# A change to a kernel

A Trainium2 kernel in raw Bass. Each change is traced through the code before it is run; then its result is given, and at the end why.

## The inputs

From the reference program:

~~~python
kernel_name = 'mk_gnn_ffn_d4_gnn_r16_95bd05'
~~~

The reference program's inputs, by name, type and shape:

~~~text
x: float32 [3125, 256]
src: int32 [50000]
dst: int32 [50000]
edge_attr_256: float32 [50000, 256]
L0_gnn_W_lin: float32 [256, 256]
L0_gnn_b_lin: float32 [256]
L0_gnn_W_gat: float32 [256, 256]
L0_gnn_attn_l: float32 [8, 32]
L0_gnn_attn_r: float32 [8, 32]
L0_gnn_gat_bias: float32 [256]
L0_ffn_router_w: float32 [32, 256]
L0_ffn_router_b: float32 [32]
L0_ffn_W1: float32 [32, 256, 64]
L0_ffn_b1: float32 [32, 64]
L0_ffn_W2: float32 [32, 64, 256]
L0_ffn_b2: float32 [32, 256]
L1_gnn_W1: float32 [256, 256]
L1_gnn_b1: float32 [256]
L1_gnn_W2: float32 [256, 256]
L1_gnn_b2: float32 [256]
L1_gnn_W3: float32 [256, 256]
L1_gnn_b3: float32 [256]
L1_gnn_W4: float32 [8, 256]
L1_gnn_b4: float32 [8]
L1_gnn_W5: float32 [8, 256]
L1_gnn_b5: float32 [8]
L1_ffn_Wr: float32 [256, 8]
L1_ffn_br: float32 [8]
L1_ffn_W1: float32 [8, 256, 512]
L1_ffn_b1: float32 [8, 512]
L1_ffn_W2: float32 [8, 512, 256]
L1_ffn_b2: float32 [8, 256]
L1_ffn_gamma: float32 [256]
L1_ffn_beta: float32 [256]
L2_gnn_W1: float32 [4, 256, 512]
L2_gnn_b1: float32 [4, 512]
L2_gnn_bn1_gamma: float32 [4, 512]
L2_gnn_bn1_beta: float32 [4, 512]
L2_gnn_W2: float32 [4, 512, 256]
L2_gnn_b2: float32 [4, 256]
L2_gnn_bn2_gamma: float32 [4, 256]
L2_gnn_bn2_beta: float32 [4, 256]
L2_ffn_Wg: float32 [256, 8]
L2_ffn_bg: float32 [8]
L2_ffn_bias: float32 [8]
L2_ffn_W1: float32 [8, 256, 512]
L2_ffn_b1: float32 [8, 512]
L2_ffn_W2: float32 [8, 512, 256]
L2_ffn_b2: float32 [8, 256]
L3_gnn_W: float32 [256, 256]
L3_gnn_att_src: float32 [8, 32]
L3_gnn_att_dst: float32 [8, 32]
L3_gnn_bias: float32 [256]
L3_gnn_ln_gamma: float32 [256]
L3_gnn_ln_beta: float32 [256]
L3_ffn_attention_mask: float32 [8, 1, 1, 256]
L3_ffn_wr: float32 [256, 1]
L3_ffn_br: float32 [1]
L3_ffn_w1: float32 [256, 1024]
L3_ffn_b1: float32 [1024]
L3_ffn_w2: float32 [1024, 256]
L3_ffn_b2: float32 [256]
~~~

## The kernel

This version passes the check below. Parts that the changes do not touch are left out, as marked.

~~~python
from contextlib import ExitStack, contextmanager
import numpy as np
import concourse.bass as bass
from concourse import mybir
F32 = mybir.dt.float32
I32 = mybir.dt.int32
U32 = mybir.dt.uint32
BF16 = mybir.dt.bfloat16
ALU = mybir.AluOpType
ACT = mybir.ActivationFunctionType
AX = mybir.AxisListType
ENGINE = mybir.EngineType
N, E, D = 3125, 50000, 256
P = 125
T = N // P
EP = 128
CS = -(-E // EP)
KD = D // 128
H = 8
HD = D // H
QUAD = 4
RING = 64
# ... lines 23 to 25 left out
BANKS = 8
# ... lines 27 to 29 left out
RUN = RC * EP
# ... lines 31 to 33 left out
BC = RUN // BLOCKS
PAIR = 2 * P
TH = -(-T // 2)
EH = TH * H
WINDOW = 2 * 128 - H
EDGE_COLS = 512
GRP = 5
# ... lines 41 to 52 left out
    def __init__(self, steps, loads=()):
        self.steps, self.loads = steps, loads
class Steps:
    def __init__(self, eng, sem):
        self.eng, self.sem, self.n, self.i, self.per = eng, sem, 0, None, 0
    def mark(self, ins):
        ins.then_inc(self.sem, 1)
        self.n += 1
        return self.n
# ... lines 62 to 66 left out
    def then(self, ins):
        self.mark(ins)
        self.wait()
# ... lines 70 to 77 left out
def at(i, n):
    return bass.ds(i * n, n)
class Stage:
    def __init__(self, nc, g, name):
        self.nc, self.g, self.name, self.ctx, self.taken = nc, g, name, ExitStack(), []
    def __enter__(self):
        return self
    def __exit__(self, *a):
        if a[0] is None and self.taken:
            self.nc.all_engine_barrier(sems_to_clear=range(self.taken[0], self.taken[-1] + 1))
        self.ctx.close()
    def sb(self, name, shape, dt=F32):
        return self.ctx.enter_context(self.nc.sbuf_tensor(f"{self.name}_{name}", shape, dt))
    def ps(self, name, shape, dt=F32):
        return self.ctx.enter_context(self.nc.psum_tensor(f"{self.name}_{name}", shape, dt))
    def sem(self, name):
        number = self.g.first_sem + len(self.taken)
        self.taken.append(number)
        return self.ctx.enter_context(self.nc.semaphore(f"{self.name}_{name}", number))
    def sems(self, name, n):
        return [self.sem(f"{name}{i}") for i in range(n)]
    def gathers(self, n, count, first=0):
        numbers = range(first, first + n)
        got = [self.g.gather_sems[i] for i in numbers], [self.g.gathered[i] for i in numbers]
        for k, i in enumerate(numbers):
            self.g.gathered[i] += 16 * (count[k] if isinstance(count, list) else count)
        return got
    def dram(self, name, shape, dt=F32):
        return self.nc.dram_tensor(f"{self.name}_{name}", shape, dt, kind="Internal").ap()
    def block(self):
        return self.nc.Block()
# ... lines 109 to 163 left out
def over_tiles(ap):
    return ap.unsqueeze(1).to_broadcast([P, GRP, D])
def heads_of(values, i):
    return values[:, at(i, GRP), 0:D].rearrange("p t (h d) -> p t h d", h=H)
def over_heads(scales, i):
    return scales[:, at(i, GRP), :].unsqueeze(3).to_broadcast([P, GRP, H, HD])
# ... lines 170 to 172 left out
def prepare(nc, g, A):
    with Stage(nc, g, "prep") as st:
# ... lines 175 to 177 left out
        first = st.sb("first", [1, CS])
# ... lines 179 to 214 left out
        x_in, small_in, win_in, rows_in = st.sem("x_in"), st.sem("small_in"), st.sem("win_in"), st.gathers(4, 1)[0]
        tabs_out, tabs_in, made = st.sem("tabs_out"), st.sem("tabs_in"), st.sem("made")
        spread_first, summed, dv, steps_known = st.sem("spread_first"), st.sem("summed"), st.sem("dv"), st.sem("steps_known")
        node_in, node_set, chunks_known, last_in, zeroed = st.gathers(GRP, T // GRP, 8)[0], st.sem("node_set"), st.sem("chunks_known"), st.sem("last_in"), st.sem("zeroed")
        first_ready, past_ready, rows_ready, turned, wset = st.sem("first_ready"), st.sem("past_ready"), st.sem("rows_ready"), st.sem("turned"), st.sem("wset")
        with st.block() as block:
# ... lines 221 to 261 left out
            def _(pool):
# ... lines 263 to 282 left out
                for t in range(T):
                    pool.indirect_dma_start(out=chunk_dst[:, t, :], out_offset=None, in_=dst_c,
                                            in_offset=bass.IndirectOffsetOnAxis(ap=chunk_i[:, t:t + 1].bitcast(U32), axis=0),
                                            ).then_inc(node_in[t // GRP], 16)
                pool.wait_ge(steps_known, 1)
                for j in range(4):
                    pool.indirect_dma_start(
                        out=dst_rows[:, j, :], out_offset=None, in_=dst_c,
                        in_offset=bass.IndirectOffsetOnAxis(ap=ki[:, j:j + 1].bitcast(U32), axis=0),
# ... lines 292 to 422 left out
def sum_rows(nc, g, name, table, acc):
    with Stage(nc, g, name) as st:
        rows = st.sb("rows", [EP, RING, D])
        hot, part = hots(nc, g, st)
        landed, hot_ready, summed, added = (st.sem(n) for n in ("landed", "hot_ready", "summed", "added"))
        rows_in, before = ring_gathers(st)
# ... lines 429 to 447 left out
def gin(nc, g, A):
# ... lines 449 to 451 left out
    with Stage(nc, g, "gin") as st0:
        acc = st0.sb("acc", [P, T, D])
        table = st0.dram("table", (N, D))
# ... lines 455 to 491 left out
def gin_mlp(nc, g, A, layer, L, F1, acc, table):
    with Stage(nc, g, f"gin_mlp{layer}") as st:
# ... lines 494 to 498 left out
        bias, gamma, beta = (cols[:, n, :] for n in range(3))
# ... lines 500 to 513 left out
def gin_up(nc, g, A, layer, F1, acc, z1, cols, scale, shift):
    with Stage(nc, g, f"gin_up{layer}") as st:
# ... lines 516 to 527 left out
        with st.block() as block:
# ... lines 529 to 582 left out
            def _(act):
# ... lines 584 to 589 left out
                def put(i, h):
                    n = PARTS[h][1]
                    for f in range(F1):
                        act.wait_ge(z_done, (i * 2 + h) * F1 + (f + 1 + F1))
                        act.activation(z1f[:, nodes(i, h, f * N)], zp[f][:, 0:n * P], ACT.Identity,
                                       bias=cols[:, 0, f:f + 1]).then_inc(z_out, 1)
# ... lines 596 to 655 left out
def gin_back(nc, g, last, layer, F1, z2, scale, shift, acc, table):
    with Stage(nc, g, f"gin_back{layer}") as st:
        hid = st.sb("hid", [128, 2, KD, W])
        tp = [st.ps(f"tp{j}", [P, 512]) for j in range(GRP)]
        hid_ready, turned, put, table_out = (st.sem(n) for n in ("hid_ready", "turned", "put", "table_out"))
        z2f = z2[:].rearrange("p f n -> p (f n)")
        with st.block() as block:
# ... lines 663 to 694 left out
            def _(sp):
                if not last:
                    with sp.Fori(0, T // GRP) as i:
                        sp.wait_ge(put, i * GRP + 2 * GRP)
                        sp.dma_start(table.rearrange("(t p) d -> p t d", p=P)[:, at(i, GRP), :], acc[:, at(i, GRP), :]).then_inc(table_out, 16)
                    sp.wait_ge(table_out, 16 * (T // GRP))
def to_first_edges(pool, g, ready, by, values, done):
    for t in range(T):
        pool.wait_ge(ready, by * (t + 1))
        pool.indirect_dma_start(out=g.first_rows, out_offset=bass.IndirectOffsetOnAxis(ap=g.first_row[:, t:t + 1], axis=0),
                                in_=values[:, t, :], in_offset=None).then_inc(done, 16)
def edge_dst(nc, g, name, filled):
    with Stage(nc, g, name) as st0:
        gate = st0.sb("gate", [128, RUN + 1])
        with Stage(nc, g, f"{name}_put") as st:
# ... lines 710 to 712 left out
            firsts_in, block_ready, turned, put, gated = (st.sem(n) for n in ("firsts_in", "block_ready", "turned", "put", "gated"))
            by_run = firsts[:].rearrange("p (r c) h -> p c r h", r=RUNS)
            with st.block() as block:
                @block.sync
                def _(sp):
                    sp.dma_start(firsts[:], g.first_rows[0:EPAD, :].rearrange("(p c) h -> p c h", p=EP)).then_inc(firsts_in, 16)
# ... lines 719 to 726 left out
                def _(pe):
                    for c in range(RC):
                        pe.wait_ge(block_ready, c + 1)
                        if c >= 4:
                            pe.wait_ge(put, c - 3)
                        pe.transpose(tp[c % 4][:, 0:EP], block_in[:, c % 4, :], g.ident[0:EP, 0:EP]).then_inc(turned, 1)
                @block.vector
                def _(v):
                    v.tensor_scalar(gate[:], g.border[:], -1.0, 1.0, ALU.mult, ALU.add).then_inc(gated, 1)
                    for c in range(RC):
                        v.wait_ge(turned, c + 1)
                        v.tensor_copy(filled[:, c * EP:(c + 1) * EP], tp[c % 4][:, 0:EP]).then_inc(put, 1)
# ... lines 739 to 745 stand in the diff
        hot = st.sb("hot", [P, AHEAD, 2, BC])
# ... lines 747 to 754 stand in the diff
            @block.sync
            def _(sp):
                if extra is not None:
                    sp.dma_start(more[:], extra).then_inc(extra_in, 16)
                for n in range(UNITS_ALL // GROUP):
                    b, r = n // (RUNS // GROUP), n % (RUNS // GROUP) * GROUP
                    if n >= LOADS:
                        sp.wait_ge(picked, (n - LOADS + 1) * GROUP)
                    of_units = bass.AP(g.lookup.tensor, g.lookup.offset + (r * BLOCKS + b) * 2 * BC, [[0, P], [BLOCKS * 2 * BC, GROUP], [1, 2 * BC]])
# ... lines 764 to 774 stand in the diff
                    n, j = u // GROUP, u % GROUP
                    if j == 0:
                        v.wait_ge(places_in[n % LOADS], 16 * (n // LOADS) + 16)
                    if u >= AHEAD:
                        v.wait_ge(looked_up, u - AHEAD + 1)
                    for k in range(2):
                        v.tensor_scalar(hot[:, u % AHEAD, k, :], places[:, n % LOADS, j, 0, :], g.low_of[0:P, k:k + 1], None,
                                        ALU.is_equal).then_inc(hot_ready, 1)
                def pick_tiles(u):
                    n, j = u // GROUP, u % GROUP
                    v.wait_ge(looked_up, u + 1)
                    if u >= AHEAD:
                        v.wait_ge(added, u - AHEAD + 1)
                    v.scalar_tensor_tensor(pick[:, u % AHEAD, :], places[0:EH, n % LOADS, j, 1, :], g.high_of[0:EH, 0:1], found[u % AHEAD][:, 0:BC],
                                           ALU.is_equal, ALU.mult).then_inc(picked, 1)
                def put_block(b):
                    part = logit[:, b * BC:(b + 1) * BC]
                    v.wait_ge(added, (b + 1) * RUNS)
                    if extra is not None and b == 0:
                        v.wait_ge(mixed, 1)
                    v.tensor_tensor(part, part, joined[b % 2][:, 0:BC], ALU.add).then_inc(put, 1)
# ... lines 796 to 804 left out
                v.wait_ge(put, BLOCKS)
            @block.tensor
            def _(pe):
                def look_up(u):
                    pe.wait_ge(hot_ready, 2 * u + 2)
                    if u >= AHEAD:
                        pe.wait_ge(picked, u - AHEAD + 1)
# ... lines 812 to 826 left out
def segment_scans(nc, g, name, values, gate, op, out_f, out_b):
    inner, outer, empty = (ALU.add, ALU.max, -BIG) if op == "max" else (ALU.mult, ALU.add, 0.0)
    with Stage(nc, g, name) as st:
        gates = st.sb("gates", [128, 2])
        rows = st.sb("rows", [1, 4, 128])
# ... lines 832 to 835 left out
        dv, ends, turned, carried, spread_out = (st.sem(n) for n in ("dv", "ends", "turned", "carried", "spread_out"))
        first = st.sb("first", [128, RUN]) if out_b is None else None
# ... lines 838 to 885 left out
def edge_weights(nc, g, name, logit, weight, slope=None, mean=None, top=False):
    with Stage(nc, g, name) as st0:
# ... lines 888 to 904 left out
        def first(v, q):
# ... lines 906 to 929 left out
        with Stage(nc, g, f"{name}_turn") as st:
            tp = [st.ps(f"tp{j}", [EP, 512]) for j in range(4)]
            turned, put, dv = st.sem("turned"), st.sem("put"), st.sem("dv")
            blocks = [(x, n, c) for c in range(RC) for n, x in enumerate((logit, bwd) if top else (logit,))]
            wv = weight[:].rearrange("p (r c) w -> p c r w", r=RUNS)
            with st.block() as block:
                @block.tensor
                def _(pe):
                    for m, (x, n, c) in enumerate(blocks):
                        if m >= 4:
                            pe.wait_ge(put, m - 3)
                        pe.transpose(tp[m % 4][:, 0:128], x[:, c * EP:(c + 1) * EP], g.ident[:]).then_inc(turned, 1)
                @block.vector
                def _(v):
                    for m, (x, n, c) in enumerate(blocks):
                        v.wait_ge(turned, m + 1)
                        v.tensor_copy(wv[:, c, :, n * H:(n + 1) * H], tp[m % 4][:, 0:128].rearrange("p (r h) -> p r h", h=H)).then_inc(put, 1)
                    v.wait_ge(put, len(blocks))
                    if mean is not None:
# ... lines 949 to 966 stand in the diff
            own = st.ps("own", [128, 512])
            ef_in = st.sems("ef_in", SLOTS)
            projected, own_put, own_out = st.sem("projected"), st.sem("own_put"), st.sem("own_out")
            ef_v = feats_t.rearrange("(k p) e -> p k e", p=128)
        with st.block() as block:
            @block.scalar
            def _(act):
                def keep_own(b):
                    act.wait_ge(projected, SLOTS + (b + 1) * QUADS if b < LOOPS else SLOTS + LOOPS * QUADS + QUADS // 2)
                    n = EDGE_COLS if b < LOOPS else LAST
                    act.activation(kept_in[:, b * EDGE_COLS:b * EDGE_COLS + n], own[:, 0:n], ACT.Copy).then_inc(own_put, 1)
                put = 0
                for c in range(0, CS, QUAD):
                    n = min(QUAD, CS - c)
                    if edge is not None and c == (put + 1) * RING + 36:
                        keep_own(put)
                        put += 1
                    if c >= RING:
                        act.wait_ge(summed, c + n - 1 - RING + T)
                    act.activation(rows[:, c % RING:c % RING + n, D:], weight[:, c:c + n, :], ACT.Copy).then_inc(weight_ready, 1)
                if edge is not None:
                    for b in range(put, LOOPS + 1):
# ... lines 989 to 1007 stand in the diff
            def _(pe):
                def project(s, j):
                    q = j // QUAD
                    slot = q % SLOTS
# ... lines 1012 to 1014 left out
                    else:
                        pe.wait_ge(ef_in[slot], s * (16 * QUADS // SLOTS // RING) + 16 * (q // SLOTS + 1))
                        units = [(q, 0, EDGE_COLS)]
                    if q == 0:
                        pe.wait_ge(own_put, LOOPS if isinstance(s, int) else s // RING)
                    for r, lo, n in units:
                        for k in range(KD):
                            mm = pe.matmul(own[:, 0:n], g.edge_proj[:, k, (RUNS - 1 - r) * H:(RUNS - 1 - r) * H + 128], ef[:, slot, k, lo:lo + n],
                                           start=(r == 0 and k == 0), stop=(r == RUNS - 1 and k == KD - 1))
                    mm.then_inc(projected, 1)
                if edge is not None:
# ... lines 1026 to 1044 left out
def attention_in(nc, g, name, lin, w, att, feat, ends, table, el):
    with Stage(nc, g, name) as st:
# ... lines 1047 to 1063 left out
        (sent,), (before,) = st.gathers(1, T)
# ... lines 1065 to 1067 left out
        with st.block() as block:
# ... lines 1069 to 1149 left out
            def _(act):
# ... lines 1151 to 1160 left out
                def keep_feat(i, j):
                    t = i * GRP + j
                    act.wait_ge(prods, t * 2 + 2)
                    act.activation(ff[:, at(t, D)], fp[j % 2][:, 0:D], ACT.Copy).then_inc(f_out, 1)
# ... lines 1165 to 1168 left out
def gat(nc, g, A):
    norm_stats(nc, g, "gat_norm")
    with Stage(nc, g, "gat") as st0:
        table = st0.dram("table", (N, D))
        logit = st0.sb("logit", [128, RUN])
        el = st0.sb("el", [P, 2, EH])
        with Stage(nc, g, "gat_feat") as st:
            feat = st.sb("feat", [P, T, D])
            ends = st.sb("ends", [P, T, 2 * H])
# ... lines 1178 to 1188 stand in the diff
            z = st.sb("z", [P, GRP, D])
            b_in, dv = st.sem("b_in"), st.sem("dv")
            with st.block() as block:
                @block.sync
                def _(sp):
                    sp.dma_start(bias[:], spread(A["L0_gnn_gat_bias"])).then_inc(b_in, 16)
                @block.vector
                def _(v):
# ... lines 1197 to 1200 left out
                    with q.loop(T // GRP, 4) as i:
                        x = g.x[:, at(i, GRP), :]
                        q.then(v.tensor_tensor(z[:].rearrange("p t (h d) -> p t h d", h=H), heads_of(acc, i), over_heads(share, i), ALU.mult))
                        q.then(v.tensor_tensor(z[:], z[:], over_tiles(bias[:]), ALU.add))
                        q.then(v.scalar_tensor_tensor(z[:], z[:], 0.01, z[:], ALU.mult, ALU.max))
                        q.then(v.tensor_tensor(x, x, z[:], ALU.add))
def gat_loops(nc, g, A):
    norm_stats(nc, g, "loops_norm")
# ... lines 1209 to 1235 stand in the diff
                    act.activation(edge_scale[:], edge_scale[:], ACT.Exp).then_inc(exps, 1)
                    act.activation(own_scale[:], own_scale[:], ACT.Exp).then_inc(exps, 1)
                @block.vector
                def _(v):
                    q = Steps(v, dv)
                    q.then(v.tensor_tensor(own[:], ends[:, :, 0:H], ends[:, :, H:], ALU.add))
                    q.then(v.scalar_tensor_tensor(own[:], own[:], 0.2, own[:], ALU.mult, ALU.max))
                    q.then(v.tensor_scalar(den[:], acc[:, :, D:D + H], 0.0, -BIG, ALU.is_equal, ALU.mult))
                    q.then(v.tensor_tensor(edge_scale[:], acc[:, :, D + H:], den[:], ALU.add))
                    q.then(v.tensor_tensor(most[:], edge_scale[:], own[:], ALU.max))
                    q.mark(v.tensor_tensor(edge_scale[:], edge_scale[:], most[:], ALU.subtract))
                    q.then(v.tensor_tensor(own_scale[:], own[:], most[:], ALU.subtract))
                    v.sem_inc(before_exp, 1)
                    v.wait_ge(exps, 2)
                    q.then(v.tensor_tensor(den[:], acc[:, :, D:D + H], edge_scale[:], ALU.mult))
                    q.then(v.tensor_tensor(den[:], den[:], own_scale[:], ALU.add))
                    q.then(v.tensor_scalar(den[:], den[:], 1e-16, None, ALU.add))
                    q.then(v.reciprocal(den[:], den[:]))
# ... lines 1254 to 1265 stand in the diff
    with Stage(nc, g, name) as st:
        gb = st.sb("gb", [P, 2, D])
        z = st.sb("z", [P, GRP, D])
        c_in, dv = st.sem("c_in"), st.sem("dv")
        with st.block() as block:
# ... lines 1271 to 1275 left out
            def _(v):
                q = Steps(v, dv)
                v.wait_ge(c_in, 32)
                with q.loop(T // GRP, GRP + 3) as i:
                    x = g.x[:, at(i, GRP), :]
                    for j in range(GRP):
                        t = i * GRP + j
                        q.mark(v.tensor_scalar(z[:, j, :], values[:, bass.ds(t, 1), 0:D].rearrange("p t d -> p (t d)"), g.mean[:, bass.ds(t, 1)],
                                               g.rstd[:, bass.ds(t, 1)], ALU.subtract, ALU.mult))
                    q.wait()
# ... lines 1286 to 1299 stand in the diff
            @block.scalar
            def _(act):
                for c in range(0, CS, QUAD):
                    n = min(QUAD, CS - c)
                    if c >= RING:
                        act.wait_ge(summed, c + n - 1 - RING + T)
                    act.activation(rows[:, c % RING:c % RING + n, D], mean[:, c:c + n], ACT.Copy).then_inc(msg_ready, 1)
                    for k in range(c, c + n):
                        act.wait_ge(mixed, k + 1)
# ... lines 1309 to 1315 stand in the diff
                    n = min(QUAD, CS - c)
                    if c >= OWN:
                        sp.wait_ge(mixed, c + n - OWN)
                    sp.dma_start(own[:, c % OWN:c % OWN + n, :], feats_v[:, c:c + n, :]).then_inc(own_in[c % OWN // QUAD], 16)
            @block.vector
            def _(v):
                def step(s, j):
                    make_hot(v, g, hot, s, j, hot_ready)
                    n = chunks_in(s, j)
# ... lines 1325 to 1332 stand in the diff
            def _(pe):
                def quad(s, j):
                    for k, slot in enumerate(load_steps(nc, ENGINE.PE, g.slot_of, s + j, QUAD, RING - 1), j):
                        pe.wait_ge(hot_ready, s + (k + 1))
                        pe.wait_ge(added, s + (k + 1))
                        if isinstance(s, int):
                            c = min(s + k, CS - 1)
                            pe.wait_ge(msg_ready, c + 1 + c // QUAD + 1)
                        else:
                            pe.wait_ge(msg_ready, s * (QUAD + 1) // QUAD + (k + 1 + k // QUAD + 1))
                        pe.matmul(part[k % BANKS][:, 0:D + 1], hot[:, k % BANKS, :], rows[:, bass.ds(slot, 1), :].rearrange("p a d -> p (a d)"),
                                  start=True, stop=True).then_inc(summed, 1)
                for_quads(pe, quad)
def edge_gat(nc, g, A):
    norm_stats(nc, g, "edge_norm")
# ... lines 1348 to 1354 stand in the diff
            el = st1.sb("el", [P, 2, EH])
# ... lines 1356 to 1365 stand in the diff
        w1 = st.sb("w1", [128, KD, D])
        w4 = st.sb("w4", [128, KD, H])
        b1 = st.sb("b1", [128, KD])
        b45 = st.sb("b45", [1, 2 * H])
# ... lines 1370 to 1373 left out
        rows = st.sb("rows", [P, T, D])
# ... lines 1375 to 1381 left out
        (sent,), (before,) = st.gathers(1, T)
        xf = g.x[:].rearrange("p t d -> p (t d)")
        with st.block() as block:
            @block.sync
            def _(sp):
# ... lines 1387 to 1393 left out
                with sp.Fori(0, T // GRP) as i:
                    sp.wait_ge(kept, i * GRP + 2 * GRP)
                    sp.dma_start(tv[:, at(i, GRP), :], rows[:, at(i, GRP), :]).then_inc(out, 16)
                sp.wait_ge(out, 16 * (T // GRP))
                sp.wait_ge(sent, before + 16 * T)
# ... lines 1399 to 1402 left out
            def _(v):
# ... lines 1404 to 1418 left out
                def put(i, j):
# ... lines 1420 to 1550 left out
def nodes_turned(nc, g, name, x_t, heads, head_out, width, bias=None):
    with Stage(nc, g, name) as st:
# ... lines 1553 to 1560 left out
        with st.block() as block:
# ... lines 1562 to 1567 left out
            def _(v):
# ... lines 1569 to 1576 left out
                def put(i, j):
# ... lines 1578 to 1614 left out
def ffn(nc, g, name, x_t, w1, b1, w2, FB, func, tools, finish):
    with Stage(nc, g, name) as st:
# ... lines 1617 to 1619 left out
        hid_done, hid_ready, taken, put, dv = (st.sem(n) for n in ("hid_done", "hid_ready", "taken", "put", "dv"))
# ... lines 1621 to 1672 left out
def gate_rows(nc, g, name, rows, heads, logit, width, bias, weights):
    with Stage(nc, g, name) as st:
# ... lines 1675 to 1682 left out
        with st.block() as block:
# ... lines 1684 to 1692 left out
            def _(v):
# ... lines 1694 to 1703 left out
                def put(i, j):
# ... lines 1705 to 1782 left out
def seats(nc, g, name, mask, seat, expert_of, experts, top):
    TE = T * experts
    with Stage(nc, g, name) as st:
        both = st.sb("both", [P, TE])
        pid = st.sb("pid", [P, 1])
        before = st.sb("before", [P, P])
# ... lines 1789 to 1796 left out
        ends = st.sb("ends", [P, experts])
# ... lines 1798 to 1807 left out
        with st.block() as block:
# ... lines 1809 to 1816 left out
            def _(pe):
                pe.wait_ge(made, 4)
                pe.wait_ge(ready, 1)
                for n in range(banks):
                    cols = slice(n * 512, min(TE, n * 512 + 512))
                    width = cols.stop - cols.start
# ... lines 1823 to 1864 left out
def moe(nc, g, name, heads, bias, w1, b1_col, w2, b2, experts, hidden, top, relu):
    HM = min(hidden, 128)
    FB = hidden // HM
    assert top * T + experts * (P - 1) // P <= SEAT_TILES
    norm_stats(nc, g, f"{name}_norm")
    with Stage(nc, g, name) as st:
# ... lines 1871 to 1878 left out
        with Stage(nc, g, f"{name}_gate") as st1:
            rows = st1.sb("rows", [P, T, D])
            logit = st1.sb("logit", [P, T, experts])
# ... lines 1882 to 1903 left out
def expert_tiles(nc, g, name, expert_of, w1s, b1s, w2s, b2s, results, experts, hidden, HM, FB):
    BT = BODY_TILES
    with Stage(nc, g, name) as st:
        rows = st.sb("rows", [P, BT, D])
# ... lines 1908 to 1914 left out
        rows_in, y_out = st.sems("rows_in", BT), st.sems("y_out", BT)
# ... lines 1916 to 1920 left out
        with st.block() as block:
# ... lines 1922 to 1952 left out
            def _(act):
                act.sem_inc(turn_ready, BT)
                act.sem_inc(hid_ready, 3)
                with act.Fori(0, SEAT_BODIES) as i:
# ... lines 1957 to 1961 left out
                    for j, e in enumerate(es):
                        act.wait_ge(y_done, i * BT + max(j - 1, 0))
                        for f in range(FB):
                            act.wait_ge(hid_done, i * (BT * FB) + (j * FB + f + 1 + BT * FB))
                            act.activation(hid[:, BANK_OF[j], f, :], hp[(j * FB + f) % 3][:, 0:P], ACT.Relu,
                                           bias=b1s[:, bass.ds(e * FB + f, 1)]).then_inc(hid_ready, 1)
            @block.tensor
            def _(pe):
                pe.sem_inc(hid_done, BT * FB)
                with pe.Fori(0, SEAT_BODIES) as i:
# ... lines 1972 to 1978 left out
                    def first(j):
# ... lines 1980 to 1997 left out
def seats_back(nc, g, name, seat, share, results, top, relu):
    PLACES = 8
    with Stage(nc, g, name) as st:
        rows = st.sb("rows", [P, PLACES, D])
        added = st.sem("added")
        order = [(t, n) for t in range(T) for n in range(top)]
        rows_in, before = st.gathers(PLACES, [len(order[j::PLACES]) for j in range(PLACES)])
        with st.block() as block:
            @block.gpsimd
            def _(pool):
                for m, (t, n) in enumerate(order):
                    if m >= PLACES:
                        pool.wait_ge(added, m - PLACES + 1)
                    pool.indirect_dma_start(out=rows[:, m % PLACES, :], out_offset=None, in_=results,
                                            in_offset=bass.IndirectOffsetOnAxis(ap=seat[:, n, t:t + 1], axis=0)).then_inc(rows_in[m % PLACES], 16)
# ... lines 2013 to 2029 left out
def moe_all(nc, g, A):
# ... lines 2031 to 2034 left out
    with Stage(nc, g, "all") as st0:
# ... lines 2036 to 2042 left out
        with Stage(nc, g, "all_route") as st:
# ... lines 2044 to 2046 left out
            mean = st.sb("mean", [128, KD])
# ... lines 2048 to 2060 left out
            sp_ = st.ps("sp", [128, 512])
# ... lines 2062 to 2162 left out
def ffn_top(nc, g, A):
    HID = A["L3_ffn_w1"].shape[1]
    FB = HID // 128
    KEEP = int(0.5 * N) - 1
    norm_stats(nc, g, "top_norm")
    with Stage(nc, g, "top") as st0:
# ... lines 2169 to 2174 left out
        weight = st0.sb("weight", [P, T, 1])
# ... lines 2176 to 2178 left out
        before = st0.sb("before", [P, P])
# ... lines 2180 to 2182 left out
            rows = st.sb("rows", [T, P])
# ... lines 2184 to 2219 left out
        def finish(v, q, tools, t, result):
            q.wait()
            q.mark(v.tensor_tensor(y[:, t, :], result, b2s[:], ALU.add))
            w, own = weight[:, t, :], slice(t * P, t * P + P)
# ... lines 2224 to 2228 left out
        with Stage(nc, g, "top_out") as st:
# ... lines 2230 to 2232 left out
            with st.block() as block:
                @block.vector
                def _(v):
# ... lines 2236 to 2238 left out
                    q.then(v.scalar_tensor_tensor(coef[:], count[:, 0, :], float(KEEP), weight[:, :, 0], ALU.is_lt, ALU.mult))
                    with q.loop(T // GRP, 2 * GRP + 1) as i:
                        for j in range(GRP):
                            t = i * GRP + j
                            q.mark(v.tensor_scalar(n[:, j, :], g.x[:, bass.ds(t, 1), :].rearrange("p t d -> p (t d)"), g.mean[:, bass.ds(t, 1)],
# ... lines 2244 to 2250 left out
                        x = g.x[:, at(i, GRP), :]
                        q.then(v.tensor_tensor(x, x, n[:], ALU.add))
def chunks_by(s, j):
    return min(s + j, CS - 1) + 1 if isinstance(s, int) else s + (j + 1)
def chunks_in(s, j):
    if not isinstance(s, int):
        return QUAD
# ... lines 2258 to 2265 stand in the diff
                                in_offset=bass.IndirectOffsetOnAxis(ap=g.src_e[:, c:c + 1], axis=0),
                                ).then_inc(rows_in[c % RING // QUAD], 16)
def wait_for_rows(eng, rows_in, before, s, j):
    sem = j % RING // QUAD
    eng.wait_ge(rows_in[sem], (s + j // RING * RING) * (16 * QUAD // RING) + (before[sem] + 16 * chunks_in(s, j)))
# ... lines 2271 to 2279 stand in the diff
    for k, t in enumerate(load_steps(nc, ENGINE.DVE, g.tile_of, s + j, QUAD, T - 1), j):
        v.wait_ge(summed, s + (k + 1))
        v.wait_ge(added, s + (k + held))
        tile = accf[:, at(t, width)]
        v.tensor_tensor(tile, tile, part[k % held][:, 0:width], ALU.add).then_inc(added, 1)
def multiply_steps(nc, pe, g, hot, part, rows, width, hot_ready, added, ready, summed, then=None):
    def quad(s, j):
        for k, slot in enumerate(load_steps(nc, ENGINE.PE, g.slot_of, s + j, QUAD, RING - 1), j):
            pe.wait_ge(hot_ready, s + (k + 1))
            pe.wait_ge(added, s + (k + 1))
            pe.wait_ge(ready, chunks_by(s, k))
            pe.matmul(part[k % len(part)][:, 0:width], hot[:, k % BANKS, :], rows[:, bass.ds(slot, 1), 0:width].rearrange("p a d -> p (a d)"),
                      start=True, stop=True).then_inc(summed, 1)
# ... lines 2293 to 2308 left out
def keep_source_ends(v, ready, count, ends, el, kept):
    v.wait_ge(ready, count)
    by_tile = el[:].rearrange("p k (t h) -> p k t h", h=H)
    v.memset(by_tile[:, 1, T // 2:, :], 0.0).then_inc(kept, 1)
# ... lines 2313 to 2318 stand in the diff
        g.first_sem = min(nc.free_semaphores)
        g.gather_sems = [ctx.enter_context(nc.semaphore(f"gathered{i}", max(nc.free_semaphores))) for i in range(32)]
        g.gathered = [0] * 32
        g.weights_in = ctx.enter_context(nc.semaphore("weights_in", max(nc.free_semaphores)))
        g.weights_due = 0
        def sb(name, shape, dt=F32):
            return ctx.enter_context(nc.sbuf_tensor(name, shape, dt))
        g.x = sb("x", [P, T, D])
        g.ident = sb("ident", [128, 128])
        g.iota = sb("iota", [128, 128])
        g.ones = sb("ones", [128, 1])
        g.src_e = sb("src_e", [EP, C], U32)
        g.place_s = sb("place_s", [EP, S])
# ... lines 2332 to 2342 left out
        g.edge_own = nc.dram_tensor("edge_own", (128, RUN), F32, kind="Internal").ap()
        g.first_rows = nc.dram_tensor("first_rows", (EPAD + N, H), F32, kind="Internal").ap()
        g.seats = nc.dram_tensor("seats", (SEATS, D), F32, kind="Internal").ap()
        g.mean = sb("mean", [P, T])
# ... lines 2347 to 2372 left out
    rows = [np.concatenate(take([f"L2_gnn_{m}1{n}", f"L2_gnn_{m}2{n}"]), 2) for m, n in (("b", ""), ("bn", "_gamma"), ("bn", "_beta"))]
# ... lines 2374 to 2378 left out
    for n, rows in (("L0_ffn_b1", 64), ("L2_ffn_b1", 128), ("L3_ffn_b1", 128)):
# ... lines 2380 to 2389 left out
    A = {n: nc.dram_tensor(n + "_in", v.shape, mybir.dt.from_np(v.dtype), kind="ExternalInput").ap()
         for n, v in arrays.items()}
# ... lines 2392 to 2395 left out
~~~

## The check

Each version is built for the chip and then run in the instruction-level simulator with its race detector on. The run must end, and the outputs must be finite and agree with the reference within bounds. A version can fail by a data race, a semaphore race, a deadlock, NaN or inf, wrong values, a read of memory that it has not written, or a refusal by the build. The simulator fills memory that was never written with NaN and refuses most reads of bytes that still belong to an earlier tile.

## Change 1, to the kernel above

~~~diff
--- before.py
+++ after.py
@@ -739,7 +739,7 @@
                     v.wait_ge(gated, 1)
                     v.wait_ge(put, RC)
         segment_scans(nc, g, f"{name}_fill", filled, gate, "add", filled, None)
-def edge_logits(nc, g, name, el, logit, clear, extra=None):
+def edge_logits(nc, g, name, el, logit, table, ring, extra=None):
     UNITS_ALL, AHEAD, GROUP, LOADS = BLOCKS * RUNS, 3, 4, 3
     with Stage(nc, g, name) as st:
         places = st.sb("places", [P, LOADS, GROUP, 2, BC], BF16)
@@ -747,8 +747,8 @@
         pick = st.sb("pick", [EH, AHEAD, BC])
         found = [st.ps(f"found{j}", [EH, 512]) for j in range(AHEAD)]
         joined = [st.ps(f"joined{j}", [128, 512]) for j in range(2)]
-        hot_ready, looked_up, picked, added, put, cleared, mixed, extra_in = (
-            st.sem(n) for n in ("hot_ready", "looked_up", "picked", "added", "put", "cleared", "mixed", "extra_in"))
+        hot_ready, looked_up, picked, added, put, mixed, extra_in = (
+            st.sem(n) for n in ("hot_ready", "looked_up", "picked", "added", "put", "mixed", "extra_in"))
         places_in = st.sems("places_in", LOADS)
         more = st.sb("more", [128, RUN]) if extra is not None else None
         with st.block() as block:
@@ -764,11 +764,10 @@
                     sp.dma_start(places[:, n % LOADS, :, :, :].rearrange("p a n c -> p a (n c)"), of_units).then_inc(places_in[n % LOADS], 16)
             @block.gpsimd
             def _(pool):
-                pool.memset(clear[:], 0.0).then_inc(cleared, 1)
                 if extra is not None:
                     pool.wait_ge(extra_in, 16)
                     pool.tensor_tensor(logit[:], logit[:], more[:], ALU.add).then_inc(mixed, 1)
-                pool.wait_ge(cleared, 1)
+                gather_first(pool, g, table, ring)
             @block.vector
             def _(v):
                 def make_hots(u):
@@ -949,18 +948,18 @@
                         q = Steps(v, dv)
                         q.then(v.tensor_reduce(mean[:], weight[:], AX.X, ALU.add))
                         q.then(v.tensor_scalar(mean[:], mean[:], 1.0 / H, None, ALU.mult))
-def sum_heads(nc, g, name, table, weight, acc, edge=None):
+def sum_heads(nc, g, name, table, ring, weight, acc, edge=None):
     WH = weight.shape[2]
     PARTS_HELD = BANKS // 2 if edge is not None else BANKS
     SLOTS, LAST = 4, RUN - LOOPS * EDGE_COLS
     QUADS = RING // QUAD
     with Stage(nc, g, name) as st:
-        rows = st.sb("rows", [EP, RING, D + WH])
+        rows, rows_in, before = ring.rows, ring.rows_in, ring.before
         hot = st.sb("hot", [EP, BANKS, P])
         part = [st.ps(f"part{j}", [P, 512]) for j in range(PARTS_HELD)]
         hot_ready, weight_ready, msg_ready, summed, added = (
             st.sem(n) for n in ("hot_ready", "weight_ready", "msg_ready", "summed", "added"))
-        rows_in, before = ring_gathers(st)
+        cleared = st.sem("cleared")
         if edge is not None:
             feats_t, result, kept_in = edge
             ef = st.sb("ef", [128, SLOTS, KD, EDGE_COLS])
@@ -989,19 +988,22 @@
                         keep_own(b)
             @block.gpsimd
             def _(pool):
-                gather_chunks(pool, g, table, rows, rows_in, summed)
+                gather_chunks(pool, g, table, rows, rows_in, summed, RING)
             @block.vector
             def _(v):
-                by_head = "p (h d) -> p h d"
+                by_head = "p c (h d) -> p c h d"
                 def step(s, j):
                     make_hot(v, g, hot, s, j, hot_ready)
                     n = chunks_in(s, j)
                     if n:
                         v.wait_ge(weight_ready, chunks_by(s, j + n - 1) // QUAD if n == QUAD and not isinstance(s, int) else -(-chunks_by(s, j + n - 1) // QUAD))
                         wait_for_rows(v, rows_in, before, s, j)
-                    for k in range(j % RING, j % RING + n):
-                        msg = rows[:, k, 0:D].rearrange(by_head, h=H)
-                        v.tensor_tensor(msg, msg, rows[:, k, D:D + H].unsqueeze(2).to_broadcast([EP, H, HD]), ALU.mult).then_inc(msg_ready, 1)
+                    if n:
+                        k = j % RING
+                        msg = rows[:, k:k + n, 0:D].rearrange(by_head, h=H)
+                        v.tensor_tensor(msg, msg, rows[:, k:k + n, D:D + H].unsqueeze(3).to_broadcast([EP, n, H, HD]), ALU.mult).then_inc(msg_ready, n)
+                v.memset(acc[:], 0.0).then_inc(cleared, 1)
+                v.wait_ge(cleared, 1)
                 v.sem_inc(added, PARTS_HELD)
                 for_quads_ahead(v, step, lambda s, j: add_parts(nc, v, g, acc, part, D + WH, s, j, summed, added))
             @block.tensor
@@ -1178,11 +1180,12 @@
             attention_in(nc, g, "gat_in", (A["L0_gnn_W_lin"], A["L0_gnn_b_lin"]), A["L0_gnn_W_gat"],
                          [a.rearrange("h d -> (h d)") for a in (A["L0_gnn_attn_l"], A["L0_gnn_attn_r"])], feat, ends, table, el)
             edge_dst(nc, g, "gat_dst", logit)
+        ring = Ring(nc, g, st0, "ring", D + H)
+        edge_logits(nc, g, "gat_logits", el, logit, table, ring)
         weight = st0.sb("weight", [EP, C, H])
+        edge_weights(nc, g, "gat_weights", logit, weight, slope=0.2)
         acc = st0.sb("acc", [P, T, D + H])
-        edge_logits(nc, g, "gat_logits", el, logit, acc)
-        edge_weights(nc, g, "gat_weights", logit, weight, slope=0.2)
-        sum_heads(nc, g, "gat_sum", table, weight, acc, (A["edge_attr_t"], g.edge_own, logit))
+        sum_heads(nc, g, "gat_sum", table, ring, weight, acc, (A["edge_attr_t"], g.edge_own, logit))
         with Stage(nc, g, "gat_out") as st:
             bias = st.sb("bias", [P, D])
             share = st.sb("share", [P, T, H])
@@ -1209,27 +1212,33 @@
     with Stage(nc, g, "loops") as st0:
         table = st0.dram("table", (N, D))
         el = st0.sb("el", [P, 2, EH])
-        feat = st0.sb("feat", [P, T, D])
         ends = st0.sb("ends", [P, T, 2 * H])
-        attention_in(nc, g, "loops_in", None, A["L3_gnn_W"],
-                     [a.rearrange("h d -> (h d)") for a in (A["L3_gnn_att_src"], A["L3_gnn_att_dst"])], feat, ends, table, el)
+        with Stage(nc, g, "loops_feat") as st:
+            feat = st.sb("feat", [P, T, D])
+            attention_in(nc, g, "loops_in", None, A["L3_gnn_W"],
+                         [a.rearrange("h d -> (h d)") for a in (A["L3_gnn_att_src"], A["L3_gnn_att_dst"])], feat, ends, table, el)
+        ring = Ring(nc, g, st0, "ring", D + 2 * H)
         weight = st0.sb("weight", [EP, C, 2 * H])
-        acc = st0.sb("acc", [P, T, D + 2 * H])
         with Stage(nc, g, "loops_soft") as st:
             logit = st.sb("logit", [128, RUN])
             edge_dst(nc, g, "loops_dst", logit)
-            edge_logits(nc, g, "loops_logits", el, logit, acc)
+            edge_logits(nc, g, "loops_logits", el, logit, table, ring)
             edge_weights(nc, g, "loops_weights", logit, weight, slope=0.2, top=True)
-        sum_heads(nc, g, "loops_sum", table, weight, acc)
+        acc = st0.sb("acc", [P, T, D + 2 * H])
+        sum_heads(nc, g, "loops_sum", table, ring, weight, acc)
         with Stage(nc, g, "loops_join") as st:
+            feat = st.sb("feat", [P, T, D])
+            feat_in = st.sem("feat_in")
             own, most, edge_scale, own_scale, den = (st.sb(n, [P, T, H]) for n in ("own", "most", "edge_scale", "own_scale", "den"))
             bias = st.sb("bias", [P, D])
-            z = st.sb("z", [P, 2, GRP, D])
+            z = st.sb("z", [P, GRP, D])
             b_in, dv, before_exp, exps = st.sem("b_in"), st.sem("dv"), st.sem("before_exp"), st.sem("exps")
             with st.block() as block:
                 @block.sync
                 def _(sp):
                     sp.dma_start(bias[:], spread(A["L3_gnn_bias"])).then_inc(b_in, 16)
+                    for t in range(0, T, GRP):
+                        sp.dma_start(feat[:, t:t + GRP, :], table.rearrange("(t p) d -> p t d", p=P)[:, t:t + GRP, :]).then_inc(feat_in, 16)
                 @block.scalar
                 def _(act):
                     act.wait_ge(before_exp, 1)
@@ -1254,12 +1263,12 @@
                     q.mark(v.tensor_tensor(edge_scale[:], edge_scale[:], den[:], ALU.mult))
                     q.then(v.tensor_tensor(own_scale[:], own_scale[:], den[:], ALU.mult))
                     v.wait_ge(b_in, 16)
+                    v.wait_ge(feat_in, 16 * (T // GRP))
                     with q.loop(T // GRP, 4) as i:
-                        by_head = [z[:, n, :, :].rearrange("p t (h d) -> p t h d", h=H) for n in range(2)]
-                        q.mark(v.tensor_tensor(by_head[0], heads_of(acc, i), over_heads(edge_scale, i), ALU.mult))
-                        q.then(v.tensor_tensor(by_head[1], heads_of(feat, i), over_heads(own_scale, i), ALU.mult))
-                        q.then(v.tensor_tensor(z[:, 0, :, :], z[:, 0, :, :], z[:, 1, :, :], ALU.add))
-                        q.then(v.tensor_tensor(acc[:, at(i, GRP), 0:D], z[:, 0, :, :], over_tiles(bias[:]), ALU.add))
+                        q.mark(v.tensor_tensor(z[:].rearrange("p t (h d) -> p t h d", h=H), heads_of(acc, i), over_heads(edge_scale, i), ALU.mult))
+                        q.then(v.tensor_tensor(heads_of(feat, i), heads_of(feat, i), over_heads(own_scale, i), ALU.mult))
+                        q.then(v.tensor_tensor(z[:], z[:], feat[:, at(i, GRP), :], ALU.add))
+                        q.then(v.tensor_tensor(acc[:, at(i, GRP), 0:D], z[:], over_tiles(bias[:]), ALU.add))
         norm_stats(nc, g, "loops_out_norm", acc)
         add_normed(nc, g, "loops_out", acc, A["L3_gnn_ln_gamma"], A["L3_gnn_ln_beta"])
 def add_normed(nc, g, name, values, gamma, beta):
@@ -1286,14 +1295,14 @@
                     q.then(v.tensor_tensor(z[:], z[:], over_tiles(gb[:, 0, :]), ALU.mult))
                     q.then(v.tensor_tensor(z[:], z[:], over_tiles(gb[:, 1, :]), ALU.add))
                     q.then(v.tensor_tensor(x, x, z[:], ALU.add))
-def sum_edges(nc, g, name, table, feats, mean, acc):
+def sum_edges(nc, g, name, table, ring, feats, mean, acc):
     with Stage(nc, g, name) as st:
-        rows = st.sb("rows", [EP, RING, D + 1])
+        rows, rows_in, before = ring.rows, ring.rows_in, ring.before
         own = st.sb("own", [EP, RING // 2, D])
         hot, part = hots(nc, g, st)
         hot_ready, mixed, msg_ready, summed, added = (st.sem(n) for n in ("hot_ready", "mixed", "msg_ready", "summed", "added"))
         own_in = st.sems("own_in", RING // 2 // QUAD)
-        rows_in, before = ring_gathers(st)
+        cleared = st.sem("cleared")
         feats_v = feats.rearrange("(c p) d -> p c d", p=EP)
         OWN = RING // 2
         with st.block() as block:
@@ -1309,7 +1318,7 @@
                         act.activation(rows[:, k % RING, 0:D], rows[:, k % RING, 0:D], ACT.Copy, scale=mean[:, k:k + 1]).then_inc(msg_ready, 1)
             @block.gpsimd
             def _(pool):
-                gather_chunks(pool, g, table, rows, rows_in, summed)
+                gather_chunks(pool, g, table, rows, rows_in, summed, RING)
             @block.sync
             def _(sp):
                 for c in range(0, CS, QUAD):
@@ -1325,8 +1334,11 @@
                     if n:
                         wait_for_rows(v, rows_in, before, s, j)
                         v.wait_ge(own_in[j % OWN // QUAD], s * 16 // OWN + (16 * (j // OWN) + 16))
-                    for k in range(j % RING, j % RING + n):
-                        v.tensor_tensor(rows[:, k, 0:D], rows[:, k, 0:D], own[:, k % OWN, :], ALU.add).then_inc(mixed, 1)
+                    if n:
+                        k = j % RING
+                        v.tensor_tensor(rows[:, k:k + n, 0:D], rows[:, k:k + n, 0:D], own[:, k % OWN:k % OWN + n, :], ALU.add).then_inc(mixed, n)
+                v.memset(acc[:], 0.0).then_inc(cleared, 1)
+                v.wait_ge(cleared, 1)
                 v.sem_inc(added, BANKS)
                 for_quads_ahead(v, step, lambda s, j: add_parts(nc, v, g, acc, part, D + 1, s, j, summed, added))
             @block.tensor
@@ -1348,7 +1360,7 @@
     with Stage(nc, g, "edge") as st0:
         table = st0.dram("table", (N, D))
         mean = st0.sb("mean", [EP, C])
-        acc = st0.sb("acc", [P, T, D + 1])
+        ring = Ring(nc, g, st0, "ring", D + 1)
         with Stage(nc, g, "edge_soft") as st1:
             proj = st1.sb("proj", [128, KD, 2 * H])
             ends = st1.sb("ends", [P, T, 2 * H])
@@ -1356,10 +1368,11 @@
             logit = st1.sb("logit", [128, RUN])
             edge_in(nc, g, A, proj, ends, table, el)
             edge_dst(nc, g, "edge_dst", logit)
-            edge_logits(nc, g, "edge_logits", el, logit, acc, g.edge_own)
+            edge_logits(nc, g, "edge_logits", el, logit, table, ring, g.edge_own)
             weight = st1.sb("weight", [EP, C, H])
             edge_weights(nc, g, "edge_weights", logit, weight, mean=mean)
-        sum_edges(nc, g, "edge_sum", table, A["edge_attr_256"], mean, acc)
+        acc = st0.sb("acc", [P, T, D + 1])
+        sum_edges(nc, g, "edge_sum", table, ring, A["edge_attr_256"], mean, acc)
         edge_out(nc, g, A, acc)
 def edge_in(nc, g, A, proj, ends, table, el):
     with Stage(nc, g, "edge_in") as st:
@@ -2258,8 +2271,8 @@
     return max(0, min(QUAD, CS - (s + j)))
 def ring_gathers(st):
     return st.gathers(RING // QUAD, [sum(min(QUAD, CS - c) for c in range(n * QUAD, CS, RING)) for n in range(RING // QUAD)])
-def gather_chunks(pool, g, table, rows, rows_in, summed):
-    for c in range(CS):
+def gather_chunks(pool, g, table, rows, rows_in, summed, first=0):
+    for c in range(first, CS):
         if c >= RING and c % QUAD == 0:
             pool.wait_ge(summed, min(c + QUAD - 1, CS - 1) - RING + T)
         pool.indirect_dma_start(out=rows[:, c % RING, 0:D], out_offset=None, in_=table,
@@ -2271,9 +2284,9 @@
 def hots(nc, g, st):
     return st.sb("hot", [EP, BANKS, P]), [st.ps(f"part{j}", [P, 512]) for j in range(BANKS)]
 def make_hot(v, g, hot, s, j, hot_ready):
-    for k in range(j, j + QUAD):
-        v.tensor_scalar(hot[:, k % BANKS, :], g.iota[0:EP, 0:P], g.place_s[:, bass.ds(s + k, 1)], None,
-                        ALU.is_equal).then_inc(hot_ready, 1)
+    k = j % BANKS
+    v.tensor_tensor(hot[:, k:k + QUAD, :], g.iota[0:EP, 0:P].unsqueeze(1).to_broadcast([EP, QUAD, P]),
+                    g.place_s[:, bass.ds(s + j, QUAD)].unsqueeze(2).to_broadcast([EP, QUAD, P]), ALU.is_equal).then_inc(hot_ready, QUAD)
 def add_parts(nc, v, g, acc, part, width, s, j, summed, added):
     held = len(part)
     accf = acc[:].rearrange("p t w -> p (t w)")
@@ -2313,6 +2326,16 @@
     v.tensor_copy(by_tile[:, 0, :, :], ends[:, 0:T:2, 0:H]).then_inc(kept, 1)
     v.tensor_copy(by_tile[:, 1, 0:T // 2, :], ends[:, 1:T:2, 0:H]).then_inc(kept, 1)
     v.wait_ge(kept, 3)
+class Ring:
+    def __init__(self, nc, g, st, name, width):
+        self.rows = st.sb(f"{name}_rows", [EP, RING, width])
+        self.rows_in, self.before = ring_gathers(st)
+        self.width = width
+def gather_first(pool, g, table, ring):
+    for c in range(RING):
+        pool.indirect_dma_start(out=ring.rows[:, c, 0:D], out_offset=None, in_=table,
+                                in_offset=bass.IndirectOffsetOnAxis(ap=g.src_e[:, c:c + 1], axis=0),
+                                ).then_inc(ring.rows_in[c // QUAD], 16)
 def build(nc, A, out, layers):
     with ExitStack() as ctx:
         g = Core()
~~~

### Trace

1. The hunks in order.
- `edge_logits`: takes `table, ring` instead of `clear`; drops semaphore `cleared` and the Pool memset; adds `gather_first(pool, g, table, ring)`.
- `sum_heads`: `rows, rows_in, before` come from `ring`; `gather_chunks` starts at `RING`; per-chunk multiplies become one per quad with `msg_ready` +n; Vector now clears `acc`, with a new `cleared`.
- `gat`, `gat_loops`: `Ring` is made after `attention_in`; `acc` is allocated later; `feat` is reloaded from `table` under `feat_in`; `z` loses a dimension.
- `sum_edges`: the same ring, and quad-wide adds with `mixed` +n.
- `edge_gat`: `ring = Ring(...)` stands where `acc` stood, before `edge_in`.
- `make_hot`: one `tensor_tensor` per quad. New: `Ring`, `gather_first`, and `first=` in `gather_chunks`.

2. Clearing `acc`. Does anything use it before the memset? Its only users in `sum_heads` are `add_parts` on Vector, and `v.wait_ge(cleared, 1)` comes before `for_quads_ahead`. Tensor waits `added`, which `v.sem_inc(added, PARTS_HELD)` raises only later. In `edge_logits` the removed Pool wait guarded only the removed memset. Closed.

3. `make_hot`. For j = 0, 4, 8 the value `k = j % BANKS` is 0, 4, 0, so `hot[:, k:k+4, :]` stays inside 8 slots. The inputs are `iota` broadcast to [128, 4, 125] and `place_s` columns s+j to s+j+3, the same columns that the four old instructions read. `hot_ready` rises by 4 per quad, and Tensor waits `s + (k + 1)`; a wait for 1 to 4 is met when the whole quad has landed. All operands are F32 in SBUF at partition 0. Legal and ordered.

4. The quad multiply. With j = 64, k = 0: `rows[:, 0:4, 0:D]` is viewed as [128, 4, 8, 32] and the weights are broadcast along the last dimension. `over_heads` in `gat_out` already gives a `tensor_tensor` that three-free-dimension shape. At the tail CS = ceil(50000/128) = 391, so the quad at 388 has n = 3, `msg_ready` +3, total 391. In `sum_edges`, `own[:, k % OWN:k % OWN + n]` with k a multiple of 4 and OWN = 32 does not cross the end. `mixed` advances by n, while its readers wait `k + 1` and `c + n - OWN`. The counts agree.

5. The first gathers. `gather_first` issues chunks 0 to 63, each adding 16 to `rows_in[c // QUAD]`. `gather_chunks` resumes at 64. Semaphore 0 therefore gets chunks 0–3, 64–67, …, 384–387: seven groups of four, 28 chunks, 448. `ring_gathers` counts the same: `min(4, 391 - 384)` is 4, so 28. Chunk c writes columns 0:D, while in `sum_heads` ScalarE writes D onward; these are disjoint. Are rows read before landing? `wait_for_rows` still demands `before[sem] + 16 * ...`, and the Trainium skill's DMA page says that only the full count of 16 means that the data has landed. In total the ring's own accounting is right.

6. Bookkeeping of the shared gather semaphores. `Stage.gathers` takes numbers from `first=0`, records the present `g.gathered[i]` as `before`, and immediately adds the planned count. `before` is thus right only if stages that reserve the same number also perform their increments in reservation order. `Ring.__init__` now reserves numbers 0–15 at construction, ahead of the gathers. Which stage reserves between construction and `gather_first`?

7. In `gat`, `attention_in` (with `st.gathers(1, T)`) runs and closes before `Ring` is made; afterwards come `edge_logits` and `edge_weights`, whose printed lines reserve nothing. In `gat_loops`, `loops_in` is also before `Ring`; `edge_dst` shows no `gathers` call. Those two orders hold on the printed lines.

8. In `edge_gat` the order is `ring = Ring(nc, g, st0, "ring", D + 1)`, then `edge_in(...)`, `edge_dst`, `edge_logits`. Let semaphore 0 stand at b, with `g.gathered[0] = b`. `Ring` sets `ring.before[0] = b` and `g.gathered[0] = b + 448`. `edge_in` then runs `(sent,), (before,) = st.gathers(1, T)`: number 0 again, so `sent` is the same semaphore, and `before = b + 448`.

9. What arrives during `edge_in`? T = 3125/125 = 25. The scatter helper `to_first_edges` makes 25 DMAs, each `.then_inc(done, 16)`, hence 400; its call in this stage is on an omitted line, but the stage reserves exactly T. The value reaches b + 400. The sync queue holds `sp.wait_ge(sent, before + 16 * T)`, which is b + 448 + 400 = b + 848.

10. Could the missing 448 come from elsewhere? Semaphore 0's ring increments come from `gather_first`, 64 of them inside `edge_logits`, and the rest inside `sum_edges`. Both are called after `edge_in`, whose stage ends in `all_engine_barrier`, and SyncE cannot reach that while its wait stands. Pool passes the barrier only with the others, so no gather starts. Nothing clears the gather semaphores per stage: `sems_to_clear` covers only `self.taken`, which `gathers` does not extend. The wait is never met.

11. Even apart from the hang, `wait_for_rows` with `ring.before[0] = b` would be satisfied 400 too early, so rows could be read unlanded. That lies behind the hang in execution.

12. Remaining places. In `gat_loops`, `feat` is read back in five DMAs, and `feat_in` 80 is awaited in full, so shared completions do no harm. `q.loop(T // GRP, 4)` matches one `mark` plus three `then`. The in-place product on `feat` and the write to `z` are both waited before the sum. The `table` writer lies in a stage closed earlier, its lines left out. Space: during `edge_in` the ring takes 64 × 257 × 4 = 65,792 bytes where `acc` took 25 × 257 × 4 = 25,700; the full total cannot be formed from the printed lines, so a refusal remains possible but unsupported.

13. Weighing: the semaphore-0 mismatch in `edge_gat` holds on every schedule, with SyncE waiting for b + 848 while only b + 400 can arrive. The earlier-reading fault comes after it, and the other rewrites close. The forecast is a hang in `edge_in`.

Verdict before the run: it deadlocks (chance of passing: 4 in 100).

### Result

The version deadlocked.

~~~text
DeadlockException: Deadlock detected!
simulate(): machine quiescent with 5 timeline(s) still parked — deadlock:
  Core 0: PL waits for ACT, ACT waits for PL.
  The program has branches, so an instruction said to be still to come may never run.
  Core 0: PL is stuck at I-10439 (EventSemaphore, just after kernel.py:704): barrier_Pool_Activation_PE_DVE_SP_gather (Sem96) is 3 and must be >= 4. ACT I-10441 (Drain, just before kernel.py:725) would add 1, but comes 1 instruction after I-10431, where ACT is stuck; 496 more instructions would add to it.
  Core 0: ACT is stuck at I-10431 (EventSemaphore): barrier_Pool_Activation_PE_DVE_SP_release (Sem97) is 0 and must be >= 1. PL I-10440 (EventSemaphore, just before kernel.py:87) would add 4, but comes 1 instruction after I-10439, where PL is stuck; 124 more instructions would add to it.
  Core 0: SP is stuck at I-10425 (UnconditionalBranch): gathered0 (Sem255) is 1728 and must be >= 2176. PL I-10791 (DMACopy, kernel.py:2336) would add 16, but comes 23 instructions after I-10439, where PL is stuck; 249 more instructions would add to it.
  Core 0: PE is stuck at I-10433 (EventSemaphore, just after kernel.py:1469): barrier_Pool_Activation_PE_DVE_SP_release (Sem97) is 0 and must be >= 1. PL I-10440 (EventSemaphore, just before kernel.py:87) would add 4, but comes 1 instruction after I-10439, where PL is stuck; 124 more instructions would add to it.
  ... the rest is left out
~~~

## Trying a fix

Steps 8 to 10 found it: SP waits for `gathered0` at 2176, it holds 1728, and the missing 448 belongs to the ring that `Ring` reserved before `edge_in`. Reserving in `edge_logits`, where `gather_first` runs, restores the order in all three callers and leaves the SBUF layout alone.

~~~diff
--- before.py
+++ after.py
@@ -751,4 +751,5 @@
             st.sem(n) for n in ("hot_ready", "looked_up", "picked", "added", "put", "mixed", "extra_in"))
         places_in = st.sems("places_in", LOADS)
+        ring.rows_in, ring.before = ring_gathers(st)
         more = st.sb("more", [128, RUN]) if extra is not None else None
         with st.block() as block:
@@ -2330,5 +2331,4 @@
     def __init__(self, nc, g, st, name, width):
         self.rows = st.sb(f"{name}_rows", [EP, RING, width])
-        self.rows_in, self.before = ring_gathers(st)
         self.width = width
 def gather_first(pool, g, table, ring):
~~~

`edge_in` now reserves number 0 first, so its wait falls by 448 to 1728, the value reached. The ring then records its base after those 400, which also cures the early wait of step 11. `sum_heads` and `sum_edges` read the fields after `edge_logits` has set them. Space and DMA counts stay. The risk is a fault in a later stage that the hang hid, such as the reloaded `feat` or the early gathers beside other work; nothing printed points to one. Chance of passing: 86 in 100.

The patched version passed the check.

The check passes with all three callers reserving in `edge_logits`; the patched version was not run on a chip. On the printed lines only `edge_gat` had a broken order, so only there did the patch restore one. The patch cures the fault: the ring's base is taken after the scatters of `edge_in`. It adds no wait and gives up no part of the change, since `gather_first` still starts the first 64 chunks in `edge_logits`. No other printed place needs mending.

## Why change 1 failed

The rule comes from the code. `gathers` saves `g.gathered[i]` as `before` and at once adds the planned count, so stages sharing a gather semaphore must raise it in the order in which they reserve it. Before the change `sum_edges` reserved in its own stage, after `edge_in` had closed, and that protected these lines.

A chip would hang too: by the code no engine can supply the missing count (not run on a chip).

The trace in hindsight. The forecast was right, and by the real cause. Steps 8 to 10 decided it, and they hold.

Step 9 rested on a left-out line for the call in `edge_in`; the gap of exactly 448 in the message bears out the 400. Step 7 rested on left-out lines for `edge_dst` and `edge_weights`; the passing run bears it out for `edge_weights`, but leaves `edge_dst` in `gat_loops` untested, since the patched version reserves only after it. Step 12's open space doubt is settled: the build ran, and the patched version passed. Step 11's second fault, row waits met 400 too early, never ran; the patched version lacks it, since `before` is taken after `edge_in`.

To carry over. When a change moves a reservation that adds its planned count to a shared running total, list every other reservation of the same semaphore up to the increments, and check that reserving and incrementing keep the same order.
